# A change to a kernel

A Trainium2 kernel in Tile for eight cores. Each change is traced through the code before it is run; then its result is given, and at the end why.

## The inputs

From the reference program:

~~~python
kernel_name = 'mk_adj_resnorm_d4_adj_r2_f6f165'
~~~

The reference program's inputs, by name, type and shape, before any split over the cores:

~~~text
x: bfloat16 [4096, 128]
adj: bfloat16 [4096, 4096]
L0_gnn_W1: bfloat16 [128, 128]
L0_gnn_f1: bfloat16 [4096]
L0_gnn_W2: bfloat16 [128, 128]
L0_gnn_f2: bfloat16 [4096]
L1_gnn_beta: bfloat16 [1]
L2_gnn_W_msg: bfloat16 [128, 128]
L2_gnn_b_msg: bfloat16 [128]
L2_gnn_W_ih: bfloat16 [384, 128]
L2_gnn_W_hh: bfloat16 [384, 128]
L2_gnn_b_ih: bfloat16 [384]
L2_gnn_b_hh: bfloat16 [384]
L3_gnn_W_self: bfloat16 [128, 128]
L3_gnn_W_neigh: bfloat16 [128, 128]
~~~

## The kernel

This version passes the check below. Parts that the changes do not touch are left out, as marked.

~~~python
import concourse.bass as bass
from concourse import mybir
from concourse.replica_groups import CoreAddress, get_dma_mask_from_physical, logical_to_physical_core_id
F32 = mybir.dt.float32
BF16 = mybir.dt.bfloat16
ALU = mybir.AluOpType
ACT = mybir.ActivationFunctionType
ENG = mybir.EngineType
ROWS = ("core_a", "core_b", "hbm")
GROUP = [list(range(8))]
EPS = 1e-5
EPS_N = 1e-7 * EPS / (128.0 + 1e-7)
CHUNKS = ((0, 1), (1, 1), (2, 2))
OUTS = ((0, 2), (2, 1), (3, 1))
def input_shard_spec():
    return {
        "adj": (ROWS, None),
        "L0_gnn_f1": (ROWS,),
        "L0_gnn_f2": (ROWS,),
    }
def kernel(tc, ins, outs):
    nc = tc.nc
    x, adj, out = ins["x"], ins["adj"], outs[0]
    V, S, T, G = nc.vector, nc.scalar, nc.tensor, nc.gpsimd
# ... lines 25 to 28 left out
    ):
        ones = const.tile([128, 128], BF16, name="ones")
        V.memset(ones[:], 1.0)
        ident = const.tile([128, 128], BF16, name="ident")
        G.affine_select(out=ident[:], in_=ones[:], compare_op=ALU.is_equal, fill=0.0, base=0,
                        pattern=[[-1, 128]], channel_multiplier=1)
        epsc = const.tile([128, 1], F32, name="epsc")
        V.memset(epsc[:], EPS)
        mhalf = const.tile([128, 4], F32, name="mhalf")
        V.memset(mhalf[:], -0.5)
        adjn = const.tile([128, 8, 4, 512], BF16, name="adjn")
        xall = const.tile([128, 8, 4, 128], BF16, name="xall")
# ... lines 41 to 43 left out
        def load_w(eng, *ks):
            for k in ks:
                w[k] = const.tile([128, 128], BF16, name=k)
                eng.dma_start(out=w[k][:], in_=ins[k][:, :])
        f1 = const.tile([128, 4], BF16, name="f1")
        def load_adj(r, a=0, b=4):
            nc.sync.dma_start(out=adjn[:, r, a:b, :], in_=adjv[:, r, a:b, :])
        def load_x(r):
            nc.sync.dma_start(out=xall[:, r, :, :], in_=xv[:, r, :, :])
# ... lines 53 to 63 left out
        f2 = const.tile([128, 4], BF16, name="f2")
        nc.sync.dma_start(out=f2[:], in_=ins["L0_gnn_f2"][:].rearrange("(p t) -> p t", t=4))
        beta = const.tile([128, 1], BF16, name="beta")
        nc.sync.dma_start(out=beta[:], in_=ins["L1_gnn_beta"][:].unsqueeze(0).to_broadcast([128, 1]))
        for k in ("L2_gnn_W_ih", "L2_gnn_W_hh"):
            w[k] = const.tile([128, 3, 128], BF16, name=k)
# ... lines 70 to 72 left out
        xloc = const.tile([128, 4, 128], BF16, name="xloc")
        nc.sync.dma_start(out=xloc[:], in_=x[bass.ds(pid * 512, 512), :].rearrange("(p t) d -> p t d", t=4))
        bmsg = const.tile([128, 1], BF16, name="bmsg")
        nc.sync.dma_start(out=bmsg[:], in_=ins["L2_gnn_b_msg"][:].rearrange("(p o) -> p o", o=1))
        bih = const.tile([128, 3], BF16, name="bih")
        nc.sync.dma_start(out=bih[:], in_=ins["L2_gnn_b_ih"][:].rearrange("(g p) -> p g", p=128))
        bhh = const.tile([128, 3], BF16, name="bhh")
        nc.sync.dma_start(out=bhh[:], in_=ins["L2_gnn_b_hh"][:].rearrange("(g p) -> p g", p=128))
        brow = const.tile([128, 384], BF16, name="brow")
# ... lines 82 to 84 left out
        AT = const.tile([128, 8, 4, 512], BF16, name="AT")
        ET = const.tile([128, 8, 4, 512], BF16, name="ET")
        sets = []
        for k in range(3):
            sets.append([const.tile([128, 8, n * 130], BF16, name="g%d_%d" % (k, c)) for c, (_, n) in enumerate(CHUNKS)])
# ... lines 90 to 92 left out
        gfull = {n: [sets[s][c] for c in range(3)] for n, s in names.items()}
        gat = {n: [gfull[n][c][:, :, 0:chs[n][c][1] * wid[n]] for c in range(3)] for n in names if n != "fin"}
        mine = {n: [const.tile([128, chs[n][c][1], wid[n]], BF16, name="m_%s%d" % (n, c)) for c in range(3)] for n in names}
# ... lines 96 to 107 left out
        def gather(n, c):
            sem = cc.sems[order.index(n) * 4 + c]
            inc = cc.remote_dma_broadcast_einops(gat[n][c], mine[n][c][:, :, :].rearrange("p t d -> p (t d)"),
                                                 remote_sem=sem, repeat="R p f -> S p R f")
            cc.wait_inc(sem, inc, acquire=[gat[n][c]])
        def xj(n, c, r, tt):
            wd = wid[n]
            return gfull[n][c][:, r, tt * wd:(tt + 1) * wd]
        plan = []
        def at(t, fn, *a):
            plan.append((t, len(plan), fn, a))
        def chain(t, steps):
            for d, fn in steps:
                at(t, fn)
                t += d + 0.2
            return t
        def put(t, steps):
            for o, fn in steps:
                at(t + o, fn)
        def run():
            for t, _, fn, a in sorted(plan, key=lambda e: e[:2]):
                fn(*a)
        def greedy(ops):
            end, free, left = {}, {}, dict(ops)
            while left:
# ... lines 133 to 154 left out
        def open_pool(key, **kw):
            cm = tc.psum_pool(name=key, **kw)
            pools[key] = (cm, cm.__enter__())
        def close_pool(key):
            pools.pop(key)[0].__exit__(None, None, None)
        def bank(shape, dt, name):
            return pools["pp"][1].tile(shape, dt, name=name, tag="pp")
# ... lines 162 to 164 left out
        wtmp = const.tile([128, 4], BF16, name="wtmp")
# ... lines 166 to 169 left out
        acc1 = [accp.tile([128, n * 128], F32, name="a%d" % c, tag="a%d" % c) for c, (_, n) in enumerate(CHUNKS)]
        amx = const.tile([128, 4, 512], BF16, name="amx")
        def load_tr(r, h):
            pt = bank([128, 4, 256], BF16, "pt")
            for t in range(2):
                for q in range(4):
                    T.transpose(pt[:, q, t * 128:(t + 1) * 128], adjn[:, r, 2 * h + t, q:512:4], ident[:])
            o = AT[:, r, :, h * 256:(h + 1) * 256]
            if h == 0:
                V.tensor_copy(o, pt[:])
            else:
                S.copy(o, pt[:])
        tr7 = {}
        def tr7_t(h, g):
            tr7[h, g] = pt = bank([128, 2, 256], BF16, "pt")
            for t in range(2):
                for q in range(2):
                    T.transpose(pt[:, q, t * 128:(t + 1) * 128], adjn[:, 7, 2 * h + t, 2 * g + q:512:4], ident[:])
        def tr7_c(h, g):
            (V.tensor_copy if g else S.copy)(AT[:, 7, 2 * g:2 * g + 2, h * 256:(h + 1) * 256], tr7[h, g][:])
        def max7(h):
            V.tensor_tensor(amx[:, 2 * h:2 * h + 2, :], amx[:, 2 * h:2 * h + 2, :], adjn[:, 7, 2 * h:2 * h + 2, :], ALU.max)
        def load_max(r):
            if r == 1:
                V.tensor_tensor(amx[:], adjn[:, 0, :, :], adjn[:, 1, :, :], ALU.max)
            elif r > 1:
                V.tensor_tensor(amx[:], amx[:], adjn[:, r, :, :], ALU.max)
        def load_mm(r, gs):
            for g in gs:
                t0, nt = CHUNKS[g]
                for t in range(4):
                    T.matmul(acc1[g][:], xall[:, r, t, :], AT[:, r, t, t0 * 128:(t0 + nt) * 128],
                             start=(r == 0 and t == 0), stop=(r == 7 and t == 3))
# ... lines 203 to 210 left out
        MM = 0.066
        def proj_chain(n, wt, c, accs, relu, scale):
            t0, nt = CHUNKS[c]
            h = {}
            def a():
                h["y"] = work.tile([128, nt * 128], BF16, name="yT%d" % c)
                if relu:
                    V.tensor_scalar(h["y"][:], accs[c][:], 0.0, None, ALU.max)
                elif c < 2:
                    S.copy(h["y"][:], accs[c][:])
                else:
                    V.tensor_copy(h["y"][:], accs[c][:])
            def b():
                h["p"] = bank([128, nt, 128], F32, "ps")
                for k in range(nt):
                    T.matmul(h["p"][:, k, :], h["y"][:, k * 128:(k + 1) * 128], wt[:], start=True, stop=True)
            def d():
                if scale is None:
                    V.tensor_copy(mine[n][c][:, :, 0:128], h["p"][:])
                else:
                    V.tensor_tensor(mine[n][c][:, :, 0:128], h["p"][:],
                                    scale[:, t0:t0 + nt].unsqueeze(2).to_broadcast([128, nt, 128]), ALU.mult)
                gather(n, c)
# ... lines 234 to 254 left out
        def stage(n, natural, T0, posts, width=128, seeded=None, gaps=(0, 0), planned=False):
            accs = {}
            gs = [(t * 128, 128) for t in range(4)] if natural else [(t0 * 128, k * 128) for t0, k in CHUNKS]
            def mm(g, c, r, tt, st, sp):
                if g not in accs:
                    accs[g] = accp.tile([128, width if natural else gs[g][1]], F32, name="a%d" % g, tag="a%d" % g)
                if seeded and st:
                    seeded(g, accs)
                a = AT[:, r, CHUNKS[c][0] + tt, gs[g][0]:gs[g][0] + gs[g][1]]
                st = st and not seeded
                if natural:
                    T.matmul(accs[g][:], a, gfull[n][c][:, r, tt * wid[n]:tt * wid[n] + width], start=st, stop=sp)
                else:
                    T.matmul(accs[g][:], xj(n, c, r, tt), a, start=st, stop=sp)
# ... lines 269 to 283 left out
        def warm(t0, t1, every, pool, tag):
            h = {}
            def go():
                if not h:
                    h["t"] = pool().tile([128, 128], F32, name="wm", tag=tag)
                T.matmul(h["t"][:], ones[:], ones[:], start=True, stop=True)
            t = t0
            while t < t1:
                at(t, go)
                t += every
        am = const.tile([128, 4], BF16, name="am")
        amrow = const.tile([128, 512], BF16, name="amrow")
        bwrow = const.tile([128, 512], BF16, name="bwrow")
        bw = const.tile([128, 4], BF16, name="bw")
        hold = {}
        def spread(key, src, dst):
            def a():
                d = work.tile([128, 4, 128], BF16, name="dg")
                V.tensor_tensor(d[:], ident[:].unsqueeze(1).to_broadcast([128, 4, 128]),
                                src[:].unsqueeze(2).to_broadcast([128, 4, 128]), ALU.mult)
                hold[key] = d
            def b():
                hold[key, 1] = bank([128, 512], F32, "pr")
                T.matmul(hold[key, 1][:], ones[:], hold[key][:].rearrange("p t d -> p (t d)"), start=True, stop=True)
            def c():
                V.tensor_copy(dst[:], hold[key, 1][:])
            return [(0.4, a), (0.5, b), (0.4, c)]
        def rm1():
            V.tensor_tensor(amx[:, :, 0:256], amx[:, :, 0:256], amx[:, :, 256:512], ALU.max)
            V.tensor_tensor(amx[:, :, 0:128], amx[:, :, 0:128], amx[:, :, 128:256], ALU.max)
            V.tensor_reduce(am[:], amx[:, :, 0:128], mybir.AxisListType.X, ALU.max)
        f2f = const.tile([128, 4], F32, name="f2f")
        def bw1():
            V.tensor_copy(f2f[:], f2[:])
            c2 = work.tile([128, 4], F32, name="c2")
            V.tensor_scalar(c2[:], am[:], 1.0, 1e9, ALU.subtract, ALU.mult)
            V.tensor_tensor(c2[:], c2[:], c2[:], ALU.mult)
            b2 = work.tile([128, 3], F32, name="b2")
            V.tensor_copy(b2[:, 0:1], beta[:])
            V.tensor_scalar(b2[:, 1:2], beta[:], b2[:, 0:1], float(2.0 ** 50), ALU.mult, ALU.mult)
            V.tensor_scalar(b2[:, 2:3], beta[:], 1.0 / (128.0 + 1e-7), None, ALU.mult)
            V.tensor_scalar(b2[0:1, 0:1], beta[0:1, :], b2[0:1, 0:1], None, ALU.mult)
            V.tensor_scalar(big[:], b2[0:1, 0:1], 2500.0, None, ALU.is_gt)
            V.tensor_scalar(bw[:], c2[:], b2[:, 1:2], b2[:, 2:3], ALU.is_lt, ALU.mult)
        big = const.tile([1, 1], mybir.dt.int32, name="big")
        def load_big():
            hold["big"] = nc.values_load(big[0:1, 0:1], engines={ENG.PE, ENG.DVE, ENG.Activation, ENG.Pool, ENG.SP}, min_val=0, max_val=1)
        difs = {}
        def f_dif(r, h, eng):
            d = work.tile([128, 2, 512], BF16, name="dif", bufs=4)
            eng.tensor_tensor(d[:], AT[:, r, 2 * h:2 * h + 2, :], amrow[:].unsqueeze(1).to_broadcast([128, 2, 512]), ALU.subtract)
            difs[r, h] = d
        def f_exp(r, h):
            S.activation(ET[:, r, 2 * h:2 * h + 2, :], difs[r, h][:], ACT.Exp, scale=1e9)
        todo = [(r, h) for h in range(2) for r in range(8)]
        def exps(t, k, eng=V):
            for q in range(k):
                if todo:
                    rh = todo.pop(0)
                    at(t, f_dif, *rh, eng)
                    t += 0.65 if eng is V else 1.9
                    at(t + 0.15, f_exp, *rh)
        wT = const.tile([128, 7, 128], BF16, name="wT")
        bmsgf = const.tile([128, 1], F32, name="bmsgf")
        bin_ = const.tile([128, 1], F32, name="bin_")
        bhn = const.tile([128, 1], F32, name="bhn")
        cen = const.tile([128, 128], BF16, name="cen")
        wsi = const.tile([128, 2, 128], BF16, name="wsi")
        wq = const.tile([128, 2, 128], BF16, name="wq")
        w3h = const.tile([128, 384], BF16, name="w3h")
        w15 = const.tile([128, 384], BF16, name="w15")
        cw = const.tile([128, 128], BF16, name="cw")
        def gc1():
            pw = bank([128, 8, 128], BF16, "pw")
            T.transpose(pw[:, 0, :], w["L2_gnn_W_msg"][:], ident[:])
            for g in range(3):
                T.transpose(pw[:, 1 + g, :], w["L2_gnn_W_ih"][:, g, :], ident[:])
                T.transpose(pw[:, 4 + g, :], w["L2_gnn_W_hh"][:, g, :], ident[:])
            hold["pw"] = pw
        def gc1v():
            V.tensor_copy(wT[:], hold["pw"][:, 0:7, :])
            V.tensor_scalar(cen[:], ident[:], 1.0 / 128.0, None, ALU.subtract)
            V.tensor_copy(wsi[:, 0, :], w["L3_gnn_W_neigh"][:])
            V.tensor_tensor(wsi[:, 1, :], w["L3_gnn_W_self"][:], ident[:], ALU.add)
        def gc2a():
            hold["pq"] = bank([128, 2, 128], F32, "pq")
            for k in range(2):
                T.matmul(hold["pq"][:, k, :], wsi[:, k, :], cen[:], start=True, stop=True)
        def gc2b():
            V.tensor_copy(wq[:], hold["pq"][:])
        def gc2():
            hold["pc"] = pc = accp.tile([128, 4, 128], F32, name="pc", tag="a2")
            T.matmul(pc[:, 0, :], cen[:], ident[:], start=True, stop=True)
            for k in range(2):
                T.matmul(pc[:, 1 + k, :], wq[:, k, :], cen[:], start=True, stop=True)
            T.matmul(pc[:, 3, :], cen[:], wT[:, 0, :], start=True, stop=True)
        def gc3(k):
            pc = hold["pc"]
            if k < 2:
                V.tensor_scalar((w3h, w15)[k][:], pc[:, 0:3, :].rearrange("p a b -> p (a b)"), (0.5, 1.5)[k], None, ALU.mult)
            else:
                V.tensor_copy(cw[:], pc[:, 3, :])
        def gc4():
            V.tensor_copy(bmsgf[:], bmsg[:])
            V.tensor_copy(bin_[:], bih[:, 2:3])
            V.tensor_scalar(bhn[:], bhh[:, 2:3], 0.5, None, ALU.mult)
        rdeg = const.tile([128, 4], F32, name="rdeg")
        T2 = T1 + 2.65
        at(T1 + 3.65, rm1)
        put(T1 + 5.3, [(o, fn) for o, (_, fn) in zip((0.0, 1.1, 1.2), spread("am", am, amrow))])
        exps(T2 + 3.9, 1, G)
        exps(T2 + 4.1, 2)
        T3 = stage("s1", False, T2, lambda c, accs: proj_chain("xw2", w["L0_gnn_W2"], c, accs, True, None))
        def post3(t, accs):
            def a():
                V.tensor_scalar(mine["s2"][t][:, 0, :], accs[t][:, 0:128], f2f[:, t:t + 1], None, ALU.mult)
                gather("s2", t)
            def b():
                V.tensor_scalar(rdeg[:, t:t + 1], accs[t][:, 128:129], 1.0, None, ALU.max)
            return [(0.3, a), (0.1, b)]
        exps(T3 + 0.5, 2, G)
        exps(T3 + 0.65, 6)
        at(T3 + 2.7, bw1)
        exps(T3 + 5.0, 1, G)
        at(T2 + 7.2, gc1v)
        at(T2 + 8.6, gc2a)
        at(T2 + 9.6, gc2b)
        at(T3 + 7.6, gc4)
        T4 = stage("xw2", True, T3, post3, width=129)
        sp_bw = [fn for _, fn in spread("bw", bw, bwrow)]
        at(T4 - 1.6, sp_bw[0])
        at(T4 + 1.0, lambda: V.reciprocal(rdeg[:], rdeg[:]))
        qT = const.tile([128, 512], BF16, name="qT")
        def bn(z, key):
            hold[key, "st"] = work.tile([128, 6], F32, name="st", bufs=6)
            V.bn_stats(hold[key, "st"][:], z)
        def aggr(key):
            hold[key] = work.tile([128, 2], F32, name="mv", bufs=8)
            V.bn_aggr(hold[key][:], hold[key, "st"][:])
        def add_eps(o, key, eps):
            V.tensor_scalar(o, hold[key][:, 1:2], float(eps), None, ALU.add)
        def pow_(key, k):
            hold[key, "rs"] = work.tile([128, k], F32, name="rs%d" % k, bufs=6)
            G.tensor_tensor(hold[key, "rs"][:], hold[key, "ve"][:], mhalf[:, 0:k], ALU.pow)
        def ve(key, k):
            hold[key, "ve"] = work.tile([128, k], F32, name="ve%d" % k, bufs=6)
        def norm(o, z, key, r):
            V.tensor_scalar(o, z, hold[key][:, 0:1], r, ALU.subtract, ALU.mult)
        ops = {}
        def add(t, new):
            for n, (prio, eng, d, deps, fn) in new.items():
                ops[n, t] = (prio, eng, d, [(k, t) if isinstance(k, str) else k for k in deps], fn)
        acc4 = {}
        def mm4(g, c, r):
            if g not in acc4:
                acc4[g] = accp.tile([128, 128], F32, name="s4_%d" % g, tag="a%d" % g)
                T.matmul(acc4[g][:], ident[:], xloc[:, g, :], start=True, stop=False)
            T.matmul(acc4[g][:], AT[:, r, c, g * 128:(g + 1) * 128], xj("s2", min(c, 2), r, max(c - 2, 0)), start=False, stop=(c, r) == (3, 7))
        def post4(t):
            c = min(t, 2)
            k = t - CHUNKS[c][0]
            key = ("4", t)
            sl = slice(t * 128, (t + 1) * 128)
            h = {}
            def b():
                aggr(key)
                ve(key, 1)
                add_eps(hold[key, "ve"][:], key, EPS_N)
                ve(("4x", t), 1)
                add_eps(hold[("4x", t), "ve"][:], key, EPS)
            def d():
                h["xn"] = work.tile([128, 128], BF16, name="xn")
                norm(h["xn"][:], acc4[t][:], key, hold[key, "rs"][:])
            def e():
                if t < 2:
                    h["pt"] = bank([128, 128], BF16, "ptq")
                else:
                    h["pt"] = accp.tile([128, 128], BF16, name="ptq%d" % t, tag="a%d" % (t - 2))
                T.transpose(h["pt"][:], h["xn"][:], ident[:])
            def f():
                V.tensor_copy(mine["xn"][c][:, k, :], h["pt"][:])
                if t != 2:
                    gather("xn", c)
            def g():
                V.tensor_tensor(qT[:, sl], h["pt"][:], bwrow[:, sl], ALU.mult)
            def i():
                norm(mine["x1"][c][:, k, 0:128], acc4[t][:], key, hold[("4x", t), "rs"][:])
                if t != 2:
                    gather("x1", c)
            p = t - 300
            return {
                "bn4": (p, "DVE", 0.2, [("mm4", t, 3, 6)], lambda: bn(acc4[t][:], key)),
                "st4": (p, "DVE", 0.41, ["bn4"], b),
                "pow4": (p, "POOL", 0.5, ["st4"], lambda: pow_(key, 1)),
                "xn": (p, "DVE", 0.32, ["pow4"], d),
                "tr4": (p, "PE", 0.07, ["xn"] + ([("x1", t - 2)] if t > 1 else []), e),
                "cp4": (p, "DVE", 0.13, ["tr4"], f),
                "q4": (p, "DVE", 0.13, ["cp4", ("bwc",)], g),
                "pow4x": (p + 0.5, "POOL", 0.5, ["st4", ("pow4", min(t + 1, 3))], lambda: pow_(("4x", t), 1)),
                "x1": (p + 0.5, "DVE", 0.32, ["pow4x"], i),
            }
        ops["bwp",] = (-310, "PE", 0.25, [T4 + 0.6], sp_bw[1])
        ops["bwc",] = (-310, "DVE", 0.6, [("bwp",)], sp_bw[2])
        ops["gc2",] = (-60, "PE", 0.27, [("x1", 2), ("sc", 2)], gc2)
        for q in range(3):
            ops["gc3", q] = (-60, "DVE", (0.47, 0.47, 0.2)[q], [("gc2",) if not q else ("gc3", q - 1)], lambda q=q: gc3(q))
        for q, (r, h2) in enumerate(todo):
            ops["dif", q] = (-150 + q, "DVE", 0.6, [T4 + 1.0] + ([("xn", q - 2)] if q > 1 else []), lambda r=r, h2=h2: f_dif(r, h2, V))
            ops["ex", q] = (-150 + q, "ACT", 0.95, [("dif", q)], lambda r=r, h2=h2: f_exp(r, h2))
        nex = len(todo)
        s2t = (T4 - 1.2, T4 - 0.1, T4 + 1.2, T4 + 2.2)
        for g in range(4):
            add(g, post4(g))
            for c in range(4):
                for r in range(0, 8, 2):
                    ops["mm4", g, c, r] = (g - 240, "PE", 2 * MM + (MM if (c, r) == (0, 0) else 0), [T4] + ([("mm4", g, c, r - 2)] if r else [s2t[c]] + ([("mm4", g, c - 1, 6)] if c else [])),
                                           lambda g=g, c=c, r=r: (mm4(g, c, r), mm4(g, c, r + 1)))
        for c in range(3):
            t = (0, 1, 3)[c]
            ops["axn", c] = (0, None, 1.1, [("cp4", t)], None)
            ops["ax1", c] = (0, None, 1.1, [("x1", t)], None)
        att_cm = tc.sbuf_pool(name="att", bufs=3)
        def open_att():
            close_pool("pp")
            open_pool("sps", bufs=2, reuse_waits="tile")
            pools["att"] = (att_cm, att_cm.__enter__())
        oacc = {}
        def open_o(t):
            oacc[t] = accp.tile([128, 129], F32, name="o%d" % t, tag="a%d" % t)
        sf = const.tile([128, 512], F32, name="sf")
        mk = const.tile([128, 512], F32, name="mk")
        pb = const.tile([128, 512], BF16, name="pb")
        ptb = const.tile([128, 512], BF16, name="ptb")
        mx = const.tile([128, 8], F32, name="mx")
        fsum = const.tile([128, 129], F32, name="fsum")
        fall = const.tile([128, 4, 129], BF16, name="fall")
        G.memset(fall[:], 0.0)
        def fallback():
            fs = accp.tile([128, 512], F32, name="fs", tag="a2")
            fo = accp.tile([128, 129], F32, name="fo", tag="a3")
            big = hold["big"]
            def masked(lhs, rhs, a):
                for q in range(len(rhs)):
                    n = 512 // len(rhs)
                    T.matmul(fs[:, q * n:(q + 1) * n], lhs, rhs[q], start=True, stop=True)
                V.tensor_scalar(mk[:].rearrange("p (a b) -> p a b", a=4), a, 1.0, 1e9, ALU.subtract, ALU.mult)
                V.tensor_tensor(sf[:], fs[:], mk[:], ALU.add)
            with tc.If(big != 0):
                with tc.For_i(0, 4) as t:
                    q = qT[:, bass.ds(t * 128, 128)]
                    for k in range(8):
                        c, r = k // 2, 4 * (k % 2)
                        o = max(c - 2, 0) * 128
                        masked(q, [gfull["xn"][min(c, 2)][:, r:r + 4, o:o + 128]], adjn[:, r:r + 4, bass.ds(t, 1), c:512:4].rearrange("p a o b -> p (a o) b"))
                        V.tensor_reduce(mx[:, k:k + 1], sf[:], mybir.AxisListType.X, ALU.max)
                    V.tensor_reduce(mx[:, 0:1], mx[:], mybir.AxisListType.X, ALU.max)
                    V.tensor_scalar(mx[:, 1:2], mx[:, 0:1], -1.0, None, ALU.mult)
                    V.memset(fsum[:], 0.0)
                    for k in range(8):
                        c, r = k // 2, 4 * (k % 2)
                        o = max(c - 2, 0)
                        masked(q, [gfull["xn"][min(c, 2)][:, r:r + 4, o * 128:o * 128 + 128]], adjn[:, r:r + 4, bass.ds(t, 1), c:512:4].rearrange("p a o b -> p (a o) b"))
                        S.activation(pb[:], sf[:], ACT.Exp, bias=mx[:, 1:2])
                        for a in range(4):
                            T.matmul(fs[:, a * 128:(a + 1) * 128], pb[:, a * 128:(a + 1) * 128], ident[:], start=True, stop=True)
                        V.tensor_copy(ptb[:], fs[:])
                        for a in range(4):
                            T.matmul(fo[:], ptb[:, a * 128:(a + 1) * 128], gfull["x1"][min(c, 2)][:, r + a, o * 130:o * 130 + 129], start=a == 0, stop=a == 3)
                        V.tensor_tensor(fsum[:], fo[:], fsum[:], ALU.add)
                    V.reciprocal(mx[:, 0:1], fsum[:, 128:129])
                    V.tensor_scalar(fall[:, bass.ds(t, 1), 0:129].rearrange("p o d -> p (o d)"), fsum[:], mx[:, 0:1], None, ALU.mult)
                V.memset(ET[:], 0.0)
                V.memset(qT[:], 0.0)
                for k in Ps:
                    if k not in summed:
                        V.memset(Ps[k][:], 0.0)
                for t in range(2):
                    T.matmul(oacc[t][:], ident[:], ET[:, 0, 0, 0:129], start=False, stop=True)
                    T.matmul(oacc[t][:], ident[:], fall[:, t, :], start=True, stop=False)
        units = []
        for half in range(2):
            for c in range(2):
                for r in (0, 4):
                    units.append((half * 256, 2, [(c, r + q, 0) for q in range(4)]))
            if half == 0:
                for r in (0, 2, 4, 6):
                    units.append((0, 2, [(2, r + q // 2, q % 2) for q in range(4)]))
        for t in (2, 3):
            for r in (0, 4):
                units.append((t * 128, 1, [(2, r + q // 2, q % 2) for q in range(8)]))
        nu = len(units)
        Ps = {}
        def scores(k):
            if k == 0:
                open_att()
            i0, nt, bl = units[k]
            sp = pools["sps"][1].tile([128, len(bl), nt * 128], F32, name="sp", tag="sp")
            for q, (c, r, tt) in enumerate(bl):
                T.matmul(sp[:, q, :], xj("xn", c, r, tt), qT[:, i0:i0 + nt * 128], start=True, stop=True)
            Ps[k] = sp
        def expo(k):
            i0, nt, bl = units[k]
            e = pools["att"][1].tile([128, len(bl), nt * 128], BF16, name="e")
            S.activation(e[:], Ps[k][:], ACT.Exp)
            Ps[k] = e
        def mask(k):
            i0, nt, bl = units[k]
            e = Ps[k]
            P = pools["att"][1].tile([128, len(bl), nt * 128], BF16, name="P")
            c, r, _ = bl[0]
            if c < 2:
                V.tensor_tensor(P[:], e[:], ET[:, r:r + 4, c, i0:i0 + nt * 128], ALU.mult)
            else:
                V.tensor_tensor(P[:].rearrange("p (a b) i -> p a b i", b=2), e[:].rearrange("p (a b) i -> p a b i", b=2),
                                ET[:, r:r + len(bl) // 2, 2:4, i0:i0 + nt * 128], ALU.mult)
            Ps[k] = P
        first = [True] * 4
        summed = set()
        def pv_mm(k):
            summed.add(k)
            i0, nt, bl = units[k]
            for t in range(i0 // 128, i0 // 128 + nt):
                lastu = max(q for q in range(nu) if units[q][0] <= t * 128 < units[q][0] + units[q][1] * 128)
                o = t * 128 - i0
                if t not in oacc:
                    open_o(t)
                    if t > 1:
                        T.matmul(oacc[t][:], ident[:], fall[:, t, :], start=True, stop=False)
                        first[t] = False
                for q, (c, r, tt) in enumerate(bl):
                    T.matmul(oacc[t][:], Ps[k][:, q, o:o + 128], gfull["x1"][c][:, r, tt * 130:tt * 130 + 129],
                             start=first[t], stop=(k == lastu and q == len(bl) - 1))
                    first[t] = False
        at(T4 + 1.5, load_big)
        for k, (i0, nt, bl) in enumerate(units):
            c = bl[0][0]
            need = [("axn", c)] + [("q4", t) for t in range(i0 // 128, i0 // 128 + nt)]
            ops["sc", k] = (k - 100 if k > 1 else -250, "PE", 0.53, need + ([("exp", k - 2)] if k > 1 else []), lambda k=k: scores(k))
            ops["exp", k] = (k - 100, "ACT", 0.92, [("sc", k)] + ([("mask", k - 3)] if k > 2 else []), lambda k=k: expo(k))
            ops["mask", k] = (k - 100, "DVE", 0.6, [("exp", k)] + [("ex", q) for q in range(nex)][:nex if c == 2 or True else 0] + ([("apv", k - 3)] if k > 2 else []), lambda k=k: mask(k))
            ops["apv", k] = (k - 102.5, "PE", 0.53, [("mask", k), ("ax1", c)] + ([("q4", 2), ("q4", 3)] if k == 0 else [("gc3", 2)] if k == 8 else []), lambda k=k: pv_mm(k))
        x2T = const.tile([128, 512], BF16, name="x2T")
        def post5(t):
            ts = (t,)
            key = ("5", t)
            zs = {}
            def a(t):
                zs[t] = work.tile([128, 128], BF16, name="z5", bufs=4)
                zs[t, 1] = work.tile([128, 1], F32, name="rz", bufs=4)
                V.reciprocal(zs[t, 1][:], oacc[t][:, 128:129])
            def b(t):
                c = min(t, 2)
                V.scalar_tensor_tensor(zs[t][:], oacc[t][:, 0:128], zs[t, 1][:], mine["x1"][c][:, t - CHUNKS[c][0], 0:128], ALU.mult, ALU.add)
            def d(k):
                ve(key, 1)
                add_eps(hold[key, "ve"][:, k:k + 1], ("5", ts[k], 1), EPS)
            def e(k):
                t = ts[k]
                zs[t, 2] = work.tile([128, 128], BF16, name="x2n", bufs=3)
                norm(zs[t, 2][:], zs[t][:], ("5", t, 1), hold[key, "rs"][:, k:k + 1])
            def zt(t):
                zs[t, 3] = scratch(t, BF16, "zt")
                T.transpose(zs[t, 3][:], zs[t][:], ident[:])
            def zc(t):
                zs[t, 4] = work.tile([128, 128], BF16, name="zT", bufs=3)
                (V.tensor_copy if t < 2 else S.copy)(zs[t, 4][:], zs[t, 3][:])
            def px(t):
                zs[t, 5] = scratch(t, F32, "px")
                T.matmul(zs[t, 5][:], zs[t, 4][:], cw[:], start=True, stop=True)
            def j(t):
                V.tensor_scalar(mine["x2"][t][:, 0, :], zs[t, 5][:], hold[key, "rs"][:, ts.index(t):ts.index(t) + 1], None, ALU.mult)
                gather("x2", t)
            def xt(t):
                zs[t, 6] = scratch(t, BF16, "xt")
                T.transpose(zs[t, 6][:], zs[t, 2][:], ident[:])
            def xc(t):
                V.tensor_copy(x2T[:, t * 128:(t + 1) * 128], zs[t, 6][:])
            def stats():
                aggr(("5", t, 1))
                d(0)
            p, p2 = (t - 3, t - 2.5) if t > 1 else (t - 50, t - 50)
            c_eng, c_dur = ("ACT", 0.25) if t > 1 else ("DVE", 0.13)
            return {
                "a": (p, "DVE", 0.07, [("apv", (7, 7, 13, 15)[t])], lambda: a(t)),
                "b": (p, "DVE", 0.26, ["a"], lambda: b(t)),
                "zt": (p, "PE", 0.07, ["b"], lambda: zt(t)),
                "zc": (p, c_eng, c_dur, ["zt"], lambda: zc(t)),
                "px": (p, "PE", 0.07, ["zc"], lambda: px(t)),
                "bn": (p, "DVE", 0.2, ["b"], lambda: bn(zs[t][:], ("5", t, 1))),
                "stats": (p, "DVE", 0.33, ["bn"], stats),
                "pow5": (p, "POOL", 0.5, ["stats"], lambda: pow_(key, 1)),
                "j": (p, "DVE", 0.2, ["px", "pow5"], lambda: j(t)),
                "arr": (p, None, 1.1, ["j"], None),
                "xn5": (p2, "DVE", 0.13, ["pow5"], lambda: e(0)),
                "xt": (p2, "PE", 0.07, ["xn5", ("close",)] if t > 1 else ["xn5", "j"], lambda: xt(t)),
                "xc": (p2, "DVE", 0.13, ["xt"], lambda: xc(t)),
            }
        def scratch(t, dt, name):
            return bank([128, 128], dt, name) if t > 1 and name == "xt" else accp.tile([128, 128], dt, name="%s%d" % (name, t), tag="a%d" % t)
        def close_att():
            close_pool("sps")
            open_pool("pp", bufs=4, reuse_waits="tile")
        ops["close",] = (0, None, 0, [("exp", nu - 1)], close_att)
        hn = const.tile([128, 512], BF16, name="hn")
        def prep6(t):
            sl = slice(t * 128, (t + 1) * 128)
            h = {}
            def a():
                h["ph"] = bank([128, 128], F32, "ph")
                T.matmul(h["ph"][:], wT[:, 6, :], x2T[:, sl], start=True, stop=True)
            def b():
                S.activation(hn[:, sl], h["ph"][:], ACT.Identity, scale=0.5, bias=bhn[:])
            return {"ph": (t, "PE", 0.07, ["xc", ("close",)], a), "hn": (t, "ACT", 0.25, ["ph"], b)}
        s3 = const.tile([128, 4, 128], F32, name="s3")
        acc6 = {}
        def mm6(g, c, r):
            if g not in acc6:
                acc6[g] = accp.tile([128, 128], F32, name="s6_%d" % g, tag="a%d" % g)
            T.matmul(acc6[g][:], xj("x2", min(c, 2), r, max(c - 2, 0)), AT[:, r, c, g * 128:(g + 1) * 128], start=(c, r) == (0, 0), stop=(c, r) == (3, 7))
        def gru(t):
            sl = slice(t * 128, (t + 1) * 128)
            h = {}
            def wt(key, dt):
                h[key] = work.tile([128, 128], dt, name=key, bufs=3)
                return h[key]
            def relu():
                S.activation(wt("msg", BF16)[:], acc6[t][:], ACT.Relu, bias=bmsgf[:])
            def pre():
                h["p"] = accp.tile([128, 3, 128], F32, name="gates%d" % t, tag="a%d" % (t - 1)) if 0 < t < 3 else bank([128, 3, 128], F32, "gates")
                h["z3"] = bank([128, 384], F32, "z3")
                T.matmul(h["z3"][:], x2T[:, sl], w15[:], start=True, stop=False)
                for g in range(2):
                    T.matmul(h["p"][:, g, :], wT[:, 4 + g, :], x2T[:, sl], start=(g == 0), stop=False)
                    T.matmul(h["p"][:, g, :], brow[:, g * 128:(g + 1) * 128], ones[:], start=False, stop=False)
            def rz():
                for g in range(2):
                    T.matmul(h["p"][:, g, :], wT[:, 1 + g, :], h["msg"][:], start=False, stop=(g == 1))
            def trz():
                h["trz"] = work.tile([128, 2, 128], BF16, name="trz", bufs=3)
                S.activation(h["trz"][:], h["p"][:, 0:2, :], ACT.Tanh, scale=0.5)
            def v():
                V.tensor_tensor(wt("v", BF16)[:], h["trz"][:, 0, :], hn[:, sl], ALU.mult)
            def pv():
                T.matmul(h["p"][:, 2, :], wT[:, 3, :], h["msg"][:], start=True, stop=False)
                T.matmul(h["p"][:, 2, :], ident[:], hn[:, sl], start=False, stop=False)
                T.matmul(h["p"][:, 2, :], ident[:], h["v"][:], start=False, stop=True)
            def ozg():
                G.tensor_tensor(wt("u", BF16)[:], h["trz"][:, 1, :], x2T[:, sl], ALU.mult)
                G.tensor_scalar(wt("oz", BF16)[:], h["trz"][:, 1, :], -1.0, 1.0, ALU.mult, ALU.add)
            def nt():
                S.activation(wt("nT", BF16)[:], h["p"][:, 2, :], ACT.Tanh, bias=bin_[:])
            def z3g():
                T.matmul(h["z3"][:], h["u"][:], w3h[:], start=False, stop=False)
            def et():
                V.tensor_tensor(wt("eT", BF16)[:], h["oz"][:], h["nT"][:], ALU.mult)
            def z3e():
                T.matmul(h["z3"][:], h["eT"][:], w3h[:], start=False, stop=True)
            def var():
                bn(h["z3"][:, 0:128], ("6", t))
            def var2():
                aggr(("6", t))
                ve(("6", t), 1)
                add_eps(hold[("6", t), "ve"][:], ("6", t), EPS)
            def x3():
                V.tensor_scalar(mine["x3"][t][:, 0, :], h["z3"][:, 128:256], hold[("6", t), "rs"][:], None, ALU.mult)
                gather("x3", t)
            def st():
                S.activation(s3[:, t, :], h["z3"][:, 256:384], ACT.Copy, scale=hold[("6", t), "rs"][:])
            return {
                "relu": (t, "ACT", 0.25, [("mm", t, 3, 6)], relu),
                "pre": (t, "PE", 0.46, ([("relu", t - 1)] if t else [("close",)]) + ["xc"], pre),
                "rz": (t, "PE", 0.13, ["relu", "pre"], rz),
                "trz": (t, "ACT", 0.27, ["rz"], trz),
                "v": (t, "DVE", 0.13, ["trz", "hn"], v),
                "ozg": (t, "POOL", 0.64, ["trz"], ozg),
                "pv": (t, "PE", 0.2, ["v", "trz"], pv),
                "nt": (t, "ACT", 0.25, ["pv"], nt),
                "z3g": (t, "PE", 0.2, ["ozg"], z3g),
                "et": (t, "DVE", 0.13, ["ozg", "nt"], et),
                "z3e": (t, "PE", 0.2, ["et", "z3g"], z3e),
                "var": (t, "DVE", 0.2, ["z3e"], var),
                "var2": (t, "DVE", 0.4, ["var"], var2),
                "pow": (t, "POOL", 0.5, ["var2"], lambda: pow_(("6", t), 1)),
                "x3": (t, "DVE", 0.26, ["pow"], x3),
                "st": (t, "ACT", 0.25, ["x3"], st),
            }
# ... lines 770 to 774 left out
        for g in range(4):
            for c in range(4):
                for r in range(0, 8, 2):
                    ops["mm", g, c, r] = (g - 0.9, "PE", 2 * MM, ([("mm", g, c, r - 2)] if r else [("mm", g, c - 1, 6)] if c else [("px", g), ("xt", g), ("xc", g)] if g < 2 else [("j", g)]) + [("arr", c)],
                                          lambda g=g, c=c, r=r: (mm6(g, c, r), mm6(g, c, r + 1)))
        outv = out[:, :].rearrange("(r p t) d -> p r t d", p=128, t=4)
        acc7 = {}
        def mm7(g, c, r):
            if g not in acc7:
                acc7[g] = accp.tile([128, 128], F32, name="s7_%d" % g, tag="a%d" % g)
            T.matmul(acc7[g][:], AT[:, r, c, g * 128:(g + 1) * 128], xj("x3", min(c, 2), r, max(c - 2, 0)), start=(c, r) == (0, 0), stop=(c, r) == (3, 7))
        def post7(t):
            c = max(t - 1, 0)
            h = {}
            def a():
                h["z"] = work.tile([128, 128], F32, name="z", bufs=4)
                V.scalar_tensor_tensor(h["z"][:], acc7[t][:], rdeg[:, t:t + 1], s3[:, t, :], ALU.mult, ALU.add)
            def d():
                h["sq"] = work.tile([128, 128], F32, name="sq", bufs=2)
                ve(("7", t), 1)
                V.tensor_tensor_reduce(h["sq"][:], h["z"][:], h["z"][:], 1.0 / 128.0, EPS, ALU.mult, ALU.add, hold[("7", t), "ve"][:])
            def f():
                S.activation(mine["fin"][c][:, t - OUTS[c][0], :], h["z"][:], ACT.Copy, scale=hold[("7", t), "rs"][:])
            return {
                "z7": (t + 10, "DVE", 0.26, [("mm7", t, 3, 6), "st"], a),
                "sq7": (t + 10, "DVE", 0.26, ["z7"], d),
                "pow7": (t + 10, "POOL", 0.5, ["sq7"], lambda: pow_(("7", t), 1)),
                "fin": (t + 10, "ACT", 0.25, ["pow7"], f),
            }
        for t in range(4):
            add(t, post7(t))
            ops["arr3", t] = (0, None, 1.1, [("x3", t)], None)
        for g in range(4):
            for c in range(4):
                for r in range(0, 8, 2):
                    ops["mm7", g, c, r] = (g + 10, "PE", 2 * MM, [("mm7", g, c, r - 2)] if r else [("arr3", c), ("mm7", g, c - 1, 6) if c else ("nt", g + 1) if g < 2 else ("relu", g)],
                                           lambda g=g, c=c, r=r: (mm7(g, c, r), mm7(g, c, r + 1)))
        E6 = greedy(ops)
        FB = max(E6["sc", 5], E6["x1", 3], E6["gc3", 2]) + 0.01
        assert FB < min(E6["apv", 7], E6["apv", 8])
        at(FB, fallback)
        def send(cs):
            for arm in tc.SwitchCoreId([ENG.Pool], n=512):
                rank = arm.logical % 8
                phys = [logical_to_physical_core_id(arm.logical - rank + r, arm.node_id_4) for r in range(8)]
                masks = [get_dma_mask_from_physical(p, phys[0]) for p in phys]
                first = CoreAddress.from_physical(phys[0])
                for c in cs:
                    sem = cc.sems[fin_sems[c]]
                    cc.remote_dma(gat["fin"][c][:, rank, :], mine["fin"][c][:, :, :].rearrange("p t d -> p (t d)"), remote_sem=sem,
                                  pid=first.pnc, routing_id=first.rid, dma_engine_mask=masks[rank])
                    if rank == 0:
                        cc.wait_inc(sem, sum(m.bit_count() for m in masks), acquire=[gat["fin"][c]])
# ... lines 828 to 830 left out
        with tc.If(pid == 0):
            for c in range(2):
                nc.sync.dma_start(out=outv[:, :, 2 * c:2 * c + 2, :],
                                  in_=gfull["fin"][c][:, :, 0:256].rearrange("p r (t d) -> p r t d", d=128))
        ms.__exit__(None, None, None)
        pools["att"][0].__exit__(None, None, None)
# ... lines 837 to 839 left out
~~~

## The check

Each version is built for the chip and then run in the instruction-level simulator with its race detector on. The run must end, and the outputs must be finite and agree with the reference within bounds. A version can fail by a data race, a semaphore race, a deadlock, NaN or inf, wrong values, a read of memory that it has not written, or a refusal by the build. The simulator fills memory that was never written with NaN and refuses most reads of bytes that still belong to an earlier tile. Tile gives a tile its slot at its first write; tiles of one tag take their slots in the order in which the code first writes them, while other ready work may be reordered; a deadlock over slots is found when the kernel is built.

## Change 1, to the kernel above

~~~diff
--- before.py
+++ after.py
@@ -405,6 +405,7 @@
         exps(T3 + 0.65, 6)
         at(T3 + 2.7, bw1)
         exps(T3 + 5.0, 1, G)
+        exps(T3 + 7.0, 1, G)
         at(T2 + 7.2, gc1v)
         at(T2 + 8.6, gc2a)
         at(T2 + 9.6, gc2b)
@@ -482,13 +483,13 @@
                 "pow4x": (p + 0.5, "POOL", 0.5, ["st4", ("pow4", min(t + 1, 3))], lambda: pow_(("4x", t), 1)),
                 "x1": (p + 0.5, "DVE", 0.32, ["pow4x"], i),
             }
-        ops["bwp",] = (-310, "PE", 0.25, [T4 + 0.6], sp_bw[1])
+        ops["bwp",] = (-310, "PE", 0.25, [T4 + 0.3], sp_bw[1])
         ops["bwc",] = (-310, "DVE", 0.6, [("bwp",)], sp_bw[2])
         ops["gc2",] = (-60, "PE", 0.27, [("x1", 2), ("sc", 2)], gc2)
         for q in range(3):
             ops["gc3", q] = (-60, "DVE", (0.47, 0.47, 0.2)[q], [("gc2",) if not q else ("gc3", q - 1)], lambda q=q: gc3(q))
         for q, (r, h2) in enumerate(todo):
-            ops["dif", q] = (-150 + q, "DVE", 0.6, [T4 + 1.0] + ([("xn", q - 2)] if q > 1 else []), lambda r=r, h2=h2: f_dif(r, h2, V))
+            ops["dif", q] = (-150 + q, "DVE", 0.6, [T4 + 0.5], lambda r=r, h2=h2: f_dif(r, h2, V))
             ops["ex", q] = (-150 + q, "ACT", 0.95, [("dif", q)], lambda r=r, h2=h2: f_exp(r, h2))
         nex = len(todo)
         s2t = (T4 - 1.2, T4 - 0.1, T4 + 1.2, T4 + 2.2)
~~~

### Trace

1. The hunks in order.
 - Hunk 1 adds `exps(T3 + 7.0, 1, G)`. It takes one more `(r, h)` pair from `todo`, with one Pool subtract into a "dif" tile (`work`, bufs=4) and one ACT exp into `ET`.
 - Hunk 2a moves the earliest time of `("bwp",)`, a PE matmul into a "pp" bank, from T4+0.6 to T4+0.3.
 - Hunk 2b moves the earliest time of the remaining `("dif", q)` ops from T4+1.0 to T4+0.5 and drops their `("xn", q - 2)` dependency.

2. Count of `todo`: 2 × 8 = 16 pairs, h=0 first. The existing calls take 1, 2, 2, 6, 1 = 12, so the new call takes index 12, which is (4, 1). Indices 13, 14, 15, that is (5,1), (6,1), (7,1), are left. `nex = len(todo)` is computed after the calls, so it goes from 4 to 3. Every pair is still taken once, and every slice of `ET` is still written once. `ops["mask", k]` lists `range(nex)`, which names only existing ops.

3. Is the Pool subtract legal? `eng.tensor_tensor(d[:], AT[...], amrow...)` has bf16 SBUF operands only, so the rule that GpSimd cannot touch PSUM is not met. `AT[:, 4, 2:4, :]` comes from the load phase. `amrow` comes from the "am" spread, whose last step is placed at T1+6.5 = T2+3.85, before the first dif at T2+3.9. Both are written before T3+7.0.

4. Does mask now lack a dependency on the moved exp? The new exp is placed at 7.0+1.9+0.15 = T3+9.05, outside `ops`, so `mask` does not name it. Emission order then matters, since a mask emitted earlier would read unwritten `ET`. `bw1` at T3+2.7 writes `bw`, read by `sp_bw[0]` at T4-1.6, so a working order needs T4 > T3+4.3. `mask 0` needs `q4` of tiles 0 and 1 and every `ex`. Each q4 needs all `mm4` (c=3 from T4+2.2: four ops of 0.132), then bn4 0.2, st4 0.41, pow4 0.5, xn 0.32, tr4, cp4, q4, then sc and exp 0.92. That is past T4+5, hence past T3+9.3 even at this low bound. The exp precedes the mask, and Tile then adds the semaphore.

5. Could the four dif slots deadlock? Around T3, V difs stand at 0.65, 1.3, 1.95, 2.6, 3.25, 3.9 with exps 0.8 later; Pool difs at 0.5, 2.4, 5.0 have exps at 2.55, 4.45, 7.05. The new dif at 7.0 follows 2.6, 3.25, 3.9 and 5.0, and reuses the tile of 3.25, whose exp at 4.05 is already emitted. The last three difs need at most the tile of 5.0 back, whose exp waits only for its own subtract. ACT exps are emitted after their own difs, and no exp depends on a later dif. No cycle forms.

6. Did `("xn", q-2)` order data? With nex = 3 it affected only q=2. `f_dif` touches `AT`, `amrow` and its own tile; `xn` touches `acc4`, statistics and a "xn" tile. Nothing is shared, so the edge only steered DVE load. The `ex` still depends on its dif.

7. `bwp` at T4+0.3: it reads `hold["bw"]`, set by `sp_bw[0]` at T4-1.6. `bwc` follows through `("bwp",)`, then q4. Its "pp" bank is released by one DVE copy, and `close_pool("pp")` sits in `scores(0)`, which needs q4. The ordering holds.

8. `assert FB < min(E6["apv", 7], E6["apv", 8])` depends on the new timings. `greedy` is partly left out. Visible edges: apv 8 needs gc3 2; sc 5 precedes apv 7 through the two-unit chain; x1 3 has priority -296.5. gc3 2 has no edge to apv 7, but gc2 is ready after sc 2, and ACT spends 0.92 a unit against 0.6 for a mask, so DVE has about 0.32 of idle time per unit over five units. The dropped dif also frees DVE time. A failure is possible, not indicated.

9. `fallback` memsets `ET` at FB. FB ≥ sc 5, which needs exp 3, hence mask 0, hence all ops exps; the placed exp precedes mask 0 by step 4. `Ps` may hold another mixture of sp, e and P; zero `ET`, with the memset of each `Ps[k]` not in `summed`, makes each unsummed product zero. Tags a2 and a3 are still ordered by x1 3 and gc3 2.

10. Weighing: the riskiest access is the mask's read of `ET[:, 4, 2:4, :]`, closed by the time gap in step 4. The remaining doubt is the assertion on the unseen scheduler. The forecast is a pass.

Verdict before the run: it passes the check (chance of passing: 86 in 100).

### Result

The version deadlocked.

~~~text
concourse.bass_interp.DeadlockException: Deadlock detected!
Tile ptq3_1217 (needed by I-1218, InstMatmult from kernel.py::463) is waiting for a slot of tag 'a1' of pool 'accp' (bufs=1); all of that tag's slots are held by o1_1194.
If the tiles on a line above must be live at the same time, raise bufs= for their tag or give some of them another tag.
Core 0, ins I-1220, InstTensorCopy from kernel.py::465 deadlocked waiting for instruction I-1218, InstMatmult from kernel.py::463 to complete in instruction I-1220
Core 0, ins I-1221, InstRemoteDMABroadcastHostgenTriggerAnt from kernel.py::110 deadlocked waiting for instruction I-1220, InstTensorCopy from kernel.py::465 to complete in instruction I-1221
Core 0, ins I-1222, InstRemoteWaitInc from kernel.py::112 deadlocked waiting for instruction I-1221, InstRemoteDMABroadcastHostgenTriggerAnt from kernel.py::110 to complete in instruction I-1222
Core 0, ins I-1223, InstTensorScalarPtr from kernel.py::432 deadlocked waiting for instruction I-1220, InstTensorCopy from kernel.py::465 to start in instruction I-1223
Core 0, ins I-1224, InstRemoteDMABroadcastHostgenTriggerAnt from kernel.py::110 deadlocked waiting for instruction I-1223, InstTensorScalarPtr from kernel.py::432 to complete in instruction I-1224
Core 0, ins I-1224, InstRemoteDMABroadcastHostgenTriggerAnt from kernel.py::110 deadlocked waiting for instruction I-1222, InstRemoteWaitInc from kernel.py::112 to start in instruction I-1224
Core 0, ins I-1225, InstRemoteWaitInc from kernel.py::112 deadlocked waiting for instruction I-1224, InstRemoteDMABroadcastHostgenTriggerAnt from kernel.py::110 to complete in instruction I-1225
Core 0, ins I-1227, InstMatmult from kernel.py::376 deadlocked waiting for instruction I-1218, InstMatmult from kernel.py::463 to start in instruction I-1227
Core 0, ins I-1228, InstMatmult from kernel.py::378 deadlocked waiting for instruction I-1227, InstMatmult from kernel.py::376 to start in
~~~

## Trying a fix

The message's first line says that `ptq3_1217`, wanted by the transpose I-1218, needs the single `a1` slot of `accp`, held by `o1_1194`. Only `pv_mm` opens `o1`, so a pv unit was emitted before `tr4` of tile 3. `("apv", 0)` waits for `("q4", 2)` and `("q4", 3)`, but `("apv", 1)` and `("apv", 2)` name only their mask and `ax1`. Moving the exp work forward and dropping the `xn` edge readied mask 1 early enough for `apv 1` to overtake. `o1` must live through the later pv units; their masks need `q4` 3, whose path runs through this transpose: a cycle. A repair must keep every pv unit behind `apv 0`, which covers `ptq2` on `a0` too. `FB` names no pv unit either, yet `fallback` reads `oacc[0]` and `oacc[1]`; it must follow `apv 0`. The printed message is cut.

~~~diff
--- before.py
+++ after.py
@@ -623,5 +623,5 @@
             ops["exp", k] = (k - 100, "ACT", 0.92, [("sc", k)] + ([("mask", k - 3)] if k > 2 else []), lambda k=k: expo(k))
             ops["mask", k] = (k - 100, "DVE", 0.6, [("exp", k)] + [("ex", q) for q in range(nex)][:nex if c == 2 or True else 0] + ([("apv", k - 3)] if k > 2 else []), lambda k=k: mask(k))
-            ops["apv", k] = (k - 102.5, "PE", 0.53, [("mask", k), ("ax1", c)] + ([("q4", 2), ("q4", 3)] if k == 0 else [("gc3", 2)] if k == 8 else []), lambda k=k: pv_mm(k))
+            ops["apv", k] = (k - 102.5, "PE", 0.53, [("mask", k), ("ax1", c)] + ([("q4", 2), ("q4", 3)] if k == 0 else [("apv", 0)]) + ([("gc3", 2)] if k == 8 else []), lambda k=k: pv_mm(k))
         x2T = const.tile([128, 512], BF16, name="x2T")
         def post5(t):
@@ -812,5 +812,5 @@
                                            lambda g=g, c=c, r=r: (mm7(g, c, r), mm7(g, c, r + 1)))
         E6 = greedy(ops)
-        FB = max(E6["sc", 5], E6["x1", 3], E6["gc3", 2]) + 0.01
+        FB = max(E6["sc", 5], E6["x1", 3], E6["gc3", 2], E6["apv", 0]) + 0.01
         assert FB < min(E6["apv", 7], E6["apv", 8])
         at(FB, fallback)
~~~

Every pv unit now follows `apv 0`, so `o0` and `o1` are opened after the readers of `ptq2` and `ptq3`. No cycle arises, since `apv 0` needs no later unit. The added term in `FB` ensures that both accumulators exist for `fallback`. The risk is the assertion against `apv 7` and `apv 8`, or another slot order changed by the shifted schedule; `apv 7` still lies behind `apv 1` and `apv 4`, so the margin looks ample. Chance of passing: 84 in 100.

The patched version passed the check.

The run confirms that the version builds and passes; it was not run on a chip. The cause says a repair "must keep every pv unit behind `apv 0`", yet q4 edges on `apv 1` and `apv 2` would also do. "their masks need `q4` 3" holds through `apv 0` for masks 3 and 6; masks 4 to 7 need `cp4` 3. The patch also rules out the safe order in which unit 1 or 2 comes after both transposes but before `apv 0`. `greedy` is partly left out, so it is inferred that `apv 1`, and not `apv 2`, overtook, and that the new times brought this about; the printed edges leave only these two units. For `fallback`, any one of units 0 to 7 opens both accumulators, so "it must follow `apv 0`" is stricter than the need. The run does not show whether the `FB` term was needed; `apv 9` still lacks a `gc3` edge.

## Why change 1 failed

By the check, tiles of one tag are first written in code order, so the emission order settles who gets a one-slot tag. A guard on `apv 0` alone cannot order an accumulator that `if t not in oacc` lets units 1 and 2 open as well. Before the change nothing explicit protected these lines: the later masks kept those units behind, likely by timing alone.

On a chip. The build stops while the instructions are being ordered, so no program exists and nothing reaches a chip.

The trace in hindsight. Step 6 went wrong: "Nothing is shared, so the edge only steered DVE load." It tested data and not the order that the edge imposed: xn, then dif, ex, mask and apv. Its count of q=2 holds for nex = 3; before the change, with nex = 4, the edge stood on q=2 and q=3.

Step 5 searched for a slot deadlock only among the "dif" tiles. Step 9 looked at `a2` and `a3` only. No step visited `a0` and `a1`.

The printed `apv` line would have shown it: its q4 edges apply `if k == 0`, while `units[1]` is also (0, 2, ...). Step 8 weighed the new timings for the assertion alone. Step 10 was then wrong to call the assertion the remaining doubt and the mask's read of `ET` the riskiest access. The patched version adds the missing edge.

To carry over. When a change drops or moves a dependency that only paces work in a list-scheduled kernel, check every pair of tiles sharing a one-slot tag for a path of edges, direct or through other operations, from the last use of the earlier tile to every operation that may open the later tile, not just to the first in number.
